# The set of embedding fields looked up by one-hot matmul rather than by gather, extended from three to four

A Trainium2 kernel in raw Bass, reviewed for correctness before it was run.

## The reference

~~~python
import numpy as np
import jax
import jax.numpy as jnp
def _softmax(x, axis=-1):
    return jax.nn.softmax(x, axis=axis)
def _gelu(x):
    return jax.nn.gelu(x, approximate=True)
def _silu(x):
    return jax.nn.silu(x)
def _sigmoid(x):
    return jax.nn.sigmoid(x)
def _layernorm(x, axis=-1, eps=1e-05):
    m = jnp.mean(x, axis=axis, keepdims=True)
    v = jnp.var(x, axis=axis, keepdims=True)
    return (x - m) / jnp.sqrt(v + eps)
def _scatter_add(tgt, idx, src, axis=0):
    return tgt.at[idx].add(src)
def _segment_sum(src, seg, n):
    return jax.ops.segment_sum(src, seg, n)
kernel_name = 'mk_dlrm_tower_d1_rec_r8_61515e'
def setup_inputs(seed: int=0):
    np.random.seed(seed)
    _w = jnp.asarray
    def _rec_inputs():
        import jax
        import jax.numpy as jnp
        _tk = jax.random.key(seed)
        ids = jnp.stack([jax.random.randint(jax.random.fold_in(_tk, 200 + f), (512,), 0, v, jnp.int32) for f, v in enumerate([1000, 1250, 125000, 12500, 1250, 1250, 1250, 1250, 1250, 1000, 1250, 12500, 1000, 1250, 12500, 12500, 1000, 1000, 12500, 1000, 12500, 12500, 1000, 12500, 1250, 1000])], axis=1)
        tbl_0 = 0.05 * jax.random.normal(jax.random.fold_in(_tk, 500 + 0), (1000, 128), jnp.float32)
        tbl_1 = 0.05 * jax.random.normal(jax.random.fold_in(_tk, 500 + 1), (1250, 128), jnp.float32)
        tbl_2 = 0.05 * jax.random.normal(jax.random.fold_in(_tk, 500 + 2), (125000, 128), jnp.float32)
        tbl_3 = 0.05 * jax.random.normal(jax.random.fold_in(_tk, 500 + 3), (12500, 128), jnp.float32)
        tbl_4 = 0.05 * jax.random.normal(jax.random.fold_in(_tk, 500 + 4), (1250, 128), jnp.float32)
        tbl_5 = 0.05 * jax.random.normal(jax.random.fold_in(_tk, 500 + 5), (1250, 128), jnp.float32)
        tbl_6 = 0.05 * jax.random.normal(jax.random.fold_in(_tk, 500 + 6), (1250, 128), jnp.float32)
        tbl_7 = 0.05 * jax.random.normal(jax.random.fold_in(_tk, 500 + 7), (1250, 128), jnp.float32)
        tbl_8 = 0.05 * jax.random.normal(jax.random.fold_in(_tk, 500 + 8), (1250, 128), jnp.float32)
        tbl_9 = 0.05 * jax.random.normal(jax.random.fold_in(_tk, 500 + 9), (1000, 128), jnp.float32)
        tbl_10 = 0.05 * jax.random.normal(jax.random.fold_in(_tk, 500 + 10), (1250, 128), jnp.float32)
        tbl_11 = 0.05 * jax.random.normal(jax.random.fold_in(_tk, 500 + 11), (12500, 128), jnp.float32)
        tbl_12 = 0.05 * jax.random.normal(jax.random.fold_in(_tk, 500 + 12), (1000, 128), jnp.float32)
        tbl_13 = 0.05 * jax.random.normal(jax.random.fold_in(_tk, 500 + 13), (1250, 128), jnp.float32)
        tbl_14 = 0.05 * jax.random.normal(jax.random.fold_in(_tk, 500 + 14), (12500, 128), jnp.float32)
        tbl_15 = 0.05 * jax.random.normal(jax.random.fold_in(_tk, 500 + 15), (12500, 128), jnp.float32)
        tbl_16 = 0.05 * jax.random.normal(jax.random.fold_in(_tk, 500 + 16), (1000, 128), jnp.float32)
        tbl_17 = 0.05 * jax.random.normal(jax.random.fold_in(_tk, 500 + 17), (1000, 128), jnp.float32)
        tbl_18 = 0.05 * jax.random.normal(jax.random.fold_in(_tk, 500 + 18), (12500, 128), jnp.float32)
        tbl_19 = 0.05 * jax.random.normal(jax.random.fold_in(_tk, 500 + 19), (1000, 128), jnp.float32)
        tbl_20 = 0.05 * jax.random.normal(jax.random.fold_in(_tk, 500 + 20), (12500, 128), jnp.float32)
        tbl_21 = 0.05 * jax.random.normal(jax.random.fold_in(_tk, 500 + 21), (12500, 128), jnp.float32)
        tbl_22 = 0.05 * jax.random.normal(jax.random.fold_in(_tk, 500 + 22), (1000, 128), jnp.float32)
        tbl_23 = 0.05 * jax.random.normal(jax.random.fold_in(_tk, 500 + 23), (12500, 128), jnp.float32)
        tbl_24 = 0.05 * jax.random.normal(jax.random.fold_in(_tk, 500 + 24), (1250, 128), jnp.float32)
        tbl_25 = 0.05 * jax.random.normal(jax.random.fold_in(_tk, 500 + 25), (1000, 128), jnp.float32)
        _rk = jax.random.fold_in(_tk, 7)
        r_dense_proj = -0.000520686 + 1.00062 * jax.random.normal(jax.random.fold_in(_rk, 101), (512, 128), jnp.float32)
        W_top1 = 0.0405887 * jax.random.normal(jax.random.fold_in(_tk, 801), (607, 512), jnp.float32)
        W_top2 = 0.0441942 * jax.random.normal(jax.random.fold_in(_tk, 802), (512, 256), jnp.float32)
        W_top3 = 0.0625 * jax.random.normal(jax.random.fold_in(_tk, 803), (256, 1), jnp.float32)
        b_top1 = jnp.zeros((512,), jnp.float32)
        b_top2 = jnp.zeros((256,), jnp.float32)
        return (r_dense_proj, ids, tbl_0, tbl_1, tbl_2, tbl_3, tbl_4, tbl_5, tbl_6, tbl_7, tbl_8, tbl_9, tbl_10, tbl_11, tbl_12, tbl_13, tbl_14, tbl_15, tbl_16, tbl_17, tbl_18, tbl_19, tbl_20, tbl_21, tbl_22, tbl_23, tbl_24, tbl_25, W_top1, b_top1, W_top2, b_top2, W_top3)
    r_dense_proj, ids, tbl_0, tbl_1, tbl_2, tbl_3, tbl_4, tbl_5, tbl_6, tbl_7, tbl_8, tbl_9, tbl_10, tbl_11, tbl_12, tbl_13, tbl_14, tbl_15, tbl_16, tbl_17, tbl_18, tbl_19, tbl_20, tbl_21, tbl_22, tbl_23, tbl_24, tbl_25, W_top1, b_top1, W_top2, b_top2, W_top3 = _rec_inputs()
    def _L0_rec_setup():
        import jax, jax.numpy as jnp
        import numpy as np
        key = jax.random.key(seed)
        k1, k2 = jax.random.split(key)
        B, N_SPARSE, D = (2048, 26, 128)
        dense_proj = jax.random.normal(k1, (B, D), dtype=jnp.float32)
        sparse_embs = jax.random.normal(k2, (B, N_SPARSE, D), dtype=jnp.float32)
        return {'dense_proj': dense_proj, 'sparse_embs': sparse_embs}
    _L0_rec_all = _L0_rec_setup()
    _L0_rec_in = {k: v for k, v in _L0_rec_all.items() if k in ()}
    del _L0_rec_all
    return {'r_dense_proj': r_dense_proj, 'ids': ids, 'tbl_0': tbl_0, 'tbl_1': tbl_1, 'tbl_2': tbl_2, 'tbl_3': tbl_3, 'tbl_4': tbl_4, 'tbl_5': tbl_5, 'tbl_6': tbl_6, 'tbl_7': tbl_7, 'tbl_8': tbl_8, 'tbl_9': tbl_9, 'tbl_10': tbl_10, 'tbl_11': tbl_11, 'tbl_12': tbl_12, 'tbl_13': tbl_13, 'tbl_14': tbl_14, 'tbl_15': tbl_15, 'tbl_16': tbl_16, 'tbl_17': tbl_17, 'tbl_18': tbl_18, 'tbl_19': tbl_19, 'tbl_20': tbl_20, 'tbl_21': tbl_21, 'tbl_22': tbl_22, 'tbl_23': tbl_23, 'tbl_24': tbl_24, 'tbl_25': tbl_25, 'W_top1': W_top1, 'b_top1': b_top1, 'W_top2': W_top2, 'b_top2': b_top2, 'W_top3': W_top3}
def reference(r_dense_proj, ids, tbl_0, tbl_1, tbl_2, tbl_3, tbl_4, tbl_5, tbl_6, tbl_7, tbl_8, tbl_9, tbl_10, tbl_11, tbl_12, tbl_13, tbl_14, tbl_15, tbl_16, tbl_17, tbl_18, tbl_19, tbl_20, tbl_21, tbl_22, tbl_23, tbl_24, tbl_25, W_top1, b_top1, W_top2, b_top2, W_top3):
    import jax
    import jax.numpy as jnp
    def _L0_rec_ref(dense_proj, sparse_embs):
        import jax, jax.numpy as jnp
        import numpy as np
        all_vecs = jnp.concatenate([dense_proj[:, None, :], sparse_embs], axis=1)
        n = all_vecs.shape[1]
        interactions = jnp.einsum('bnd,bmd->bnm', all_vecs, all_vecs)
        rows, cols = np.triu_indices(n, k=1)
        interact_flat = interactions[:, rows, cols]
        return jnp.concatenate([dense_proj, interact_flat], axis=1)
    e = jnp.stack([tbl_0[ids[:, 0]], tbl_1[ids[:, 1]], tbl_2[ids[:, 2]], tbl_3[ids[:, 3]], tbl_4[ids[:, 4]], tbl_5[ids[:, 5]], tbl_6[ids[:, 6]], tbl_7[ids[:, 7]], tbl_8[ids[:, 8]], tbl_9[ids[:, 9]], tbl_10[ids[:, 10]], tbl_11[ids[:, 11]], tbl_12[ids[:, 12]], tbl_13[ids[:, 13]], tbl_14[ids[:, 14]], tbl_15[ids[:, 15]], tbl_16[ids[:, 16]], tbl_17[ids[:, 17]], tbl_18[ids[:, 18]], tbl_19[ids[:, 19]], tbl_20[ids[:, 20]], tbl_21[ids[:, 21]], tbl_22[ids[:, 22]], tbl_23[ids[:, 23]], tbl_24[ids[:, 24]], tbl_25[ids[:, 25]]], axis=1)
    z = _L0_rec_ref(r_dense_proj, e)
    z = z.reshape(z.shape[0], -1)
    h = jnp.concatenate([z, r_dense_proj], axis=1)
    h = jnp.maximum(h @ W_top1 + b_top1, 0.0)
    h = jnp.maximum(h @ W_top2 + b_top2, 0.0)
    y = h @ W_top3
    return y
_drawn_inputs = setup_inputs
def setup_inputs(seed=0):
    import zlib
    import numpy as np
    out = dict(_drawn_inputs(seed))
    spreads = {'b_top1': (0.0, 0.1), 'b_top2': (0.0, 0.1)}
    factors = {}
    for name, (base, spread) in spreads.items():
        noise = np.random.default_rng([zlib.crc32(name.encode()), seed]).standard_normal(out[name].shape)
        drawn = base * np.exp(spread * noise) if base else spread * noise
        out[name] = jnp.asarray(drawn.astype(out[name].dtype))
    for name, factor in factors.items():
        out[name] = (out[name] * factor).astype(out[name].dtype)
    return out
~~~

## The kernel before

This version passed the check below.

~~~python
import concourse.bass as bass
from concourse import mybir
from contextlib import ExitStack
def dlrm_tower(nc, dense, ids, ids_t, tables, w1, b1, w2, b2, w3, y_out):
    fp32 = mybir.dt.float32
    int32 = mybir.dt.int32
    ALU = mybir.AluOpType
    ACT = mybir.ActivationFunctionType
    P = 128
    B, D = dense.shape
    F = len(tables)
    NV = F + 1
    H1, H2 = w2.shape
    TILES = B // P
    OC1, OC2 = H1 // P, H2 // P
    PAIRS = NV * (NV - 1) // 2
    HOT = [17, 20, 23]
    HOT_STEP = HOT[1] - HOT[0]
    ROWS = tables[HOT[0] - 1].shape[0]
    PC = 8
    RP = ROWS // PC
    assert all(tables[v - 1].shape[0] == ROWS for v in HOT) and RP * PC == ROWS and RP <= P
    ORDER = [v for v in range(F, -1, -1) if v not in HOT]
    UNITS = [ORDER[i:i + 4] for i in range(0, len(ORDER), 4)]
    NU = len(UNITS)
    HEAD_UNITS = 3
    HEAD_FROM = min(UNITS[HEAD_UNITS - 1])
    assert NU % 2 == 0
    SLOTS = 32
    QUAD = P // SLOTS
    CH = -(-NV // QUAD)
    SPAN = 128
    RQ = 1024 // SPAN
    FILLS = P // QUAD // RQ
    FILLED = FILLS // 2
    DVE_SAMPLES, ACT_SAMPLES = (0, 1), (2, 3)
    def pair_row(n, m):
        return D + n * NV - n * (n + 1) // 2 + m - n - 1
    ids_v = ids.rearrange("(t p) f -> t p f", p=P)
    dense_v = dense.rearrange("(t p) d -> t p d", p=P)
    ctx = ExitStack()
    with ctx:
        def sb(name, shape, dt=fp32):
            return ctx.enter_context(nc.sbuf_tensor(name, shape, dt))
        def pb(name, shape):
            return ctx.enter_context(nc.psum_tensor(name, shape, fp32))
        def sem(name):
            return ctx.enter_context(nc.semaphore(name))
        ident = sb("ident", [P, P])
        idx = sb("idx", [P, F], int32)
        vecs = sb("vecs", [P, NV, D])
        xT = sb("xT", [P, P, SLOTS])
        denseT = sb("denseT", [P, P])
        gram = sb("gram", [P, CH, P])
        w1p = sb("w1p", [P, CH, H1])
        w1d = sb("w1d", [P, 2, H1])
        w2s = sb("w2s", [P, OC1, H2])
        w3s = sb("w3s", [P, OC2])
        b1s = sb("b1s", [P, OC1])
        b2s = sb("b2s", [P, OC2])
        h1 = sb("h1", [P, OC1, P])
        h2 = sb("h2", [P, OC2, P])
        y_row = sb("y_row", [1, B])
        hot_ids = sb("hot_ids", [P, len(HOT), B], int32)
        hot_table = sb("hot_table", [RP, len(HOT), PC, D])
        row_int = sb("row_int", [P, PC], int32)
        row_no = sb("row_no", [P, PC])
        one_hot = sb("one_hot", [RP, len(HOT), PC, B])
        hotT = sb("hotT", [P, B, len(HOT)])
        ps_t = [pb(f"ps_t{i}", [P, 4, P]) for i in range(2)]
        ps_g = [pb(f"ps_g{i}", [P, RQ, SPAN]) for i in range(2)]
        ps_m = [pb(f"ps_m{i}", [P, 4, P]) for i in range(2)]
        ps_h1 = [ps_m[o // 2][:, o % 2, :] for o in range(OC1)]
        ps_h2 = [ps_m[o][:, 2, :] for o in range(OC2)]
        ps_y = ps_m[0][0:1, 3, :]
        ps_hot = [ps_g[j // 2][:, j % 2 * 4:j % 2 * 4 + 4, :].rearrange("p a b -> p (a b)") for j in range(len(HOT))]
        w1p_zeroed = sem("w1p_zeroed")
        xT_zeroed = sem("xT_zeroed")
        ident_zero = sem("ident_zero")
        ident_ready = sem("ident_ready")
        rows_counted = sem("rows_counted")
        row_no_ready = sem("row_no_ready")
        idx_head_in = sem("idx_head_in")
        idx_rest_in = sem("idx_rest_in")
        dense_in = sem("dense_in")
        gathers_begun = sem("gathers_begun")
        gathered = [sem(f"gathered{k}") for k in range(NU)]
        hot_ids_in = [sem(f"hot_ids_in{j}") for j in range(len(HOT))]
        hot_table_in = [sem(f"hot_table_in{j}") for j in range(len(HOT))]
        one_hot_ready = sem("one_hot_ready")
        hot_sums = sem("hot_sums")
        hot_moved = sem("hot_moved")
        hot_placed = sem("hot_placed")
        w1d_in = sem("w1d_in")
        w1d_added = sem("w1d_added")
        w1p_in = sem("w1p_in")
        w2_in = sem("w2_in")
        bias_in = sem("bias_in")
        transposed = sem("transposed")
        xT_dve = sem("xT_dve")
        xT_act = sem("xT_act")
        dots = [sem(f"dots{r}") for r in range(2)]
        gram_dve = [sem(f"gram_dve{r}") for r in range(2)]
        gram_act = [sem(f"gram_act{r}") for r in range(2)]
        h1_sums = [sem(f"h1_sums{i}") for i in range(2)]
        h1_dve = sem("h1_dve")
        h1_act = sem("h1_act")
        h2_sums = sem("h2_sums")
        h2_dve = sem("h2_dve")
        h2_act = sem("h2_act")
        y_sums = sem("y_sums")
        y_copied = sem("y_copied")
        y_stored = sem("y_stored")
        def evacuate_unit(copy, k):
            vs = UNITS[k]
            a = 0
            while a < len(vs):
                e = a + 1
                while e < len(vs) and vs[e] == vs[e - 1] - 1:
                    e += 1
                lo = len(vs) - e
                src = ps_t[k % 2][:, lo:lo + e - a, :].rearrange("p v b -> p b v")
                last = copy(xT[:, :, vs[e - 1]:vs[a] + 1], src)
                a = e
            return last
        def evacuate_gram(copy, i, samples):
            for s in samples:
                own = ps_g[i % 2][SLOTS * s:SLOTS * (s + 1), :, 0:QUAD * QUAD * CH]
                own = own.rearrange("p q (s c g) -> p s g c q", s=QUAD, g=QUAD)[:, s]
                for g in range(QUAD):
                    dst = gram[SLOTS * g:SLOTS * (g + 1), :, i * RQ * QUAD:(i + 1) * RQ * QUAD]
                    dst = dst.rearrange("p c (q s) -> p s c q", s=QUAD)[:, s]
                    last = copy(dst, own[:, g])
            return last
        def wait(eng, signal, value):
            if not isinstance(value, int) or value > 0:
                eng.wait_ge(signal, value)
        block = ctx.enter_context(nc.Block())
        @block.sync
        def _(sp):
            def load_idx_head(t):
                sp.dma_start(idx[:, HEAD_FROM - 1:F], ids_v[t][:, HEAD_FROM - 1:F]).then_inc(idx_head_in, 16)
            def load_idx_rest(t):
                sp.dma_start(idx[:, 0:HEAD_FROM - 1], ids_v[t][:, 0:HEAD_FROM - 1]).then_inc(idx_rest_in, 16)
            def load_dense(t):
                sp.dma_start(vecs[:, 0, :], dense_v[t]).then_inc(dense_in, 16)
            load_idx_head(0)
            for j, v in enumerate(HOT):
                sp.dma_start(hot_ids[:, j, :], ids_t[v - 1:v, :].to_broadcast([P, B])).then_inc(hot_ids_in[j], 16)
                sp.dma_start(hot_table[:, j, :, :], tables[v - 1].rearrange("(p c) d -> p c d", c=PC)
                             ).then_inc(hot_table_in[j], 16)
                if j == 0:
                    load_idx_rest(0)
            load_dense(0)
            sp.dma_start(w1d[:, 0, :], w1[0:D, :]).then_inc(w1d_in, 16)
            sp.dma_start(w1d[:, 1, :], w1[D + PAIRS:D + PAIRS + D, :]).then_inc(w1d_in, 16)
            with nc.allow_non_contiguous_dma(reason="biases and the last layer, once, under 2 KB each"):
                sp.dma_start(b1s[:, :], b1.rearrange("(c p) -> p c", p=P)).then_inc(bias_in, 16)
                sp.dma_start(b2s[:, :], b2.rearrange("(c p) -> p c", p=P)).then_inc(bias_in, 16)
                sp.dma_start(w2s[:, :, :], w2.rearrange("(c p) n -> p c n", p=P)).then_inc(w2_in, 16)
                sp.dma_start(w3s[:, :], w3.rearrange("(c p) o -> p (c o)", p=P)).then_inc(w2_in, 16)
            sp.wait_ge(w1p_zeroed, 1)
            for n in range(F):
                p0 = SLOTS * (n % QUAD) + n + 1
                sp.dma_start(w1p[p0:p0 + F - n, n // QUAD, :],
                             w1[pair_row(n, n + 1):pair_row(n, F) + 1, :]).then_inc(w1p_in, 16)
            for t in range(1, TILES):
                sp.wait_ge(transposed, NU * (t - 1) + HEAD_UNITS)
                load_idx_head(t)
                sp.wait_ge(transposed, NU * t)
                load_idx_rest(t)
                load_dense(t)
            sp.wait_ge(y_copied, TILES)
            sp.dma_start(y_out.rearrange("b o -> o b"), y_row[:, :]).then_inc(y_stored, 16)
            sp.wait_ge(y_stored, 16)
        @block.gpsimd
        def _(pool):
            nc.gpsimd.memset(ident[:], 0.0).then_inc(ident_zero, 1)
            nc.gpsimd.iota(row_int[:], pattern=[[1, PC]], base=0, channel_multiplier=PC).then_inc(rows_counted, 1)
            pool.wait_ge(ident_zero, 1)
            nc.gpsimd.affine_select(out=ident[:], in_=ident[:], compare_op=ALU.not_equal, fill=1.0, base=0,
                                    pattern=[[-1, P]], channel_multiplier=1).then_inc(ident_ready, 1)
            def gather_tile(t):
                for k in range(NU):
                    if k == 0:
                        pool.wait_ge(idx_head_in, 16 * (t + 1))
                        pool.sem_inc(gathers_begun, 1)
                    if k == HEAD_UNITS:
                        pool.wait_ge(idx_rest_in, 16 * (t + 1))
                        pool.sem_inc(gathers_begun, 1)
                    for v in UNITS[k]:
                        if v > 0:
                            nc.gpsimd.indirect_dma_start(
                                vecs[:, v, :], None, tables[v - 1],
                                bass.IndirectOffsetOnAxis(ap=idx[:, v - 1:v].bitcast(mybir.dt.uint32), axis=0),
                            ).then_inc(gathered[k], 16)
            gather_tile(0)
            with pool.Fori(1, TILES) as t:
                gather_tile(t)
        @block.tensor
        def _(pe):
            xT_moved = [xT_dve, xT_act]
            def look_up(j):
                pe.wait_ge(hot_table_in[j], 16)
                for c in range(PC):
                    pe.wait_ge(one_hot_ready, PC * j + c + 1)
                    last = nc.tensor.matmul(ps_hot[j], hot_table[:, j, c, :], one_hot[:, j, c, :],
                                            start=(c == 0), stop=(c == PC - 1))
                last.then_inc(hot_sums, 1)
            def transpose_unit(t, k):
                pe.wait_ge(gathered[k], 16 * len([v for v in UNITS[k] if v > 0]) * (t + 1))
                if 0 in UNITS[k]:
                    pe.wait_ge(dense_in, 16 * (t + 1))
                wait(pe, xT_moved[k % 2], (NU // 2) * t + k // 2)
                for i, v in enumerate(reversed(UNITS[k])):
                    last = nc.tensor.matmul(ps_t[k % 2][:, i, :], vecs[:, v, :], ident[:], start=True, stop=True,
                                            is_transpose=True)
                last.then_inc(transposed, 1)
            def dot_products(t):
                pe.wait_ge(xT_dve, (NU // 2) * (t + 1))
                pe.wait_ge(xT_act, (NU // 2) * (t + 1))
                pe.wait_ge(hot_placed, t + 1)
                for i in range(FILLS):
                    wait(pe, gram_dve[i % 2], FILLED * t + i // 2)
                    wait(pe, gram_act[i % 2], FILLED * t + i // 2)
                    for q in range(RQ):
                        b = (i * RQ + q) * QUAD
                        m = xT[:, b:b + QUAD, :].rearrange("p b s -> p (b s)")
                        n = xT[:, b:b + QUAD, 0:CH * QUAD]
                        last = nc.tensor.matmul(ps_g[i % 2][:, q, 0:QUAD * QUAD * CH], m, n, start=True, stop=True)
                    last.then_inc(dots[i % 2], 1)
            def h1_add(w, x, start=False, stop=False):
                for o in range(OC1):
                    last = nc.tensor.matmul(ps_h1[o], w[:, o * P:(o + 1) * P], x, start=start and o % 2 == 0,
                                            stop=stop and o % 2 == 1, skip_group_check=True)
                    if stop and o % 2 == 1:
                        last.then_inc(h1_sums[o // 2], 1)
            def layer1(t):
                pe.wait_ge(w1d_added, 1)
                wait(pe, y_copied, t)
                h1_add(w1d[:, 0, :], denseT[:], start=True)
                pe.wait_ge(w1p_in, 16 * F)
                for r in range(2):
                    pe.wait_ge(gram_dve[r], FILLED * (t + 1))
                    pe.wait_ge(gram_act[r], FILLED * (t + 1))
                for c in range(CH):
                    h1_add(w1p[:, c, :], gram[:, c, :], stop=(c == CH - 1))
            def layer2(t):
                pe.wait_ge(w2_in, 32)
                pe.wait_ge(h1_dve, t + 1)
                pe.wait_ge(h1_act, t + 1)
                for c in range(OC1):
                    for o in range(OC2):
                        last = nc.tensor.matmul(ps_h2[o], w2s[:, c, o * P:(o + 1) * P], h1[:, c, :],
                                                start=(c == 0), stop=(c == OC1 - 1))
                last.then_inc(h2_sums, 1)
            def layer3(t):
                pe.wait_ge(h2_dve, t + 1)
                pe.wait_ge(h2_act, t + 1)
                for c in range(OC2):
                    last = nc.tensor.matmul(ps_y, w3s[:, c:c + 1], h2[:, c, :], start=(c == 0), stop=(c == OC2 - 1))
                last.then_inc(y_sums, 1)
            def tile(t, then_next):
                for k in range(HEAD_UNITS, NU):
                    transpose_unit(t, k)
                dot_products(t)
                layer1(t)
                if then_next:
                    transpose_unit(t + 1, 0)
                    transpose_unit(t + 1, 1)
                layer2(t)
                if then_next:
                    transpose_unit(t + 1, 2)
                layer3(t)
            pe.wait_ge(ident_ready, 1)
            for j in range(len(HOT)):
                look_up(j)
                transpose_unit(0, j)
            pe.wait_ge(hot_moved, len(HOT))
            tile(0, True)
            with pe.Fori(1, TILES - 1) as t:
                tile(t, True)
            tile(TILES - 1, False)
        @block.vector
        def _(dve):
            copy = nc.vector.tensor_copy
            def build_one_hot(j):
                dve.wait_ge(hot_ids_in[j], 16)
                for c in range(PC):
                    nc.vector.tensor_scalar(one_hot[:, j, c, :], hot_ids[0:RP, j, :], row_no[0:RP, c:c + 1], None,
                                            ALU.is_equal).then_inc(one_hot_ready, 1)
            def move_units(t, first, end):
                for k in range(first, end):
                    if k % 2 == 0:
                        dve.wait_ge(transposed, NU * t + k + 1)
                        evacuate_unit(copy, k).then_inc(xT_dve, 1)
            def move_gram(t):
                for i in range(FILLS):
                    dve.wait_ge(dots[i % 2], FILLED * t + i // 2 + 1)
                    evacuate_gram(copy, i, DVE_SAMPLES).then_inc(gram_dve[i % 2], 1)
            def tile(t, then_next):
                move_units(t, HEAD_UNITS, NU)
                move_gram(t)
                dve.wait_ge(h1_sums[0], t + 1)
                for o in range(2):
                    last = nc.vector.tensor_scalar(h1[:, o, :], ps_h1[o], b1s[:, o:o + 1], 0.0, ALU.add, ALU.max)
                last.then_inc(h1_dve, 1)
                if then_next:
                    move_units(t + 1, 0, 2)
                dve.wait_ge(h2_sums, t + 1)
                nc.vector.tensor_scalar(h2[:, 0, :], ps_h2[0], b2s[:, 0:1], 0.0, ALU.add, ALU.max).then_inc(h2_dve, 1)
                if then_next:
                    move_units(t + 1, 2, HEAD_UNITS)
                dve.wait_ge(y_sums, t + 1)
                copy(y_row[:, bass.ts(t, P)], ps_y).then_inc(y_copied, 1)
            nc.vector.memset(xT[:, :, NV:SLOTS], 0.0).then_inc(xT_zeroed, 1)
            dve.wait_ge(rows_counted, 1)
            copy(row_no[:], row_int[:]).then_inc(row_no_ready, 1)
            dve.wait_ge(row_no_ready, 1)
            for j in range(len(HOT)):
                build_one_hot(j)
                if j == 0:
                    nc.vector.memset(w1p[:], 0.0).then_inc(w1p_zeroed, 1)
                move_units(0, j, j + 1)
            dve.wait_ge(w1d_in, 32)
            nc.vector.tensor_tensor(w1d[:, 0, :], w1d[:, 0, :], w1d[:, 1, :], ALU.add).then_inc(w1d_added, 1)
            dve.wait_ge(bias_in, 32)
            tile(0, True)
            with dve.Fori(1, TILES - 1) as t:
                tile(t, True)
            tile(TILES - 1, False)
        @block.scalar
        def _(act):
            copy = nc.scalar.copy
            def place_hot(t):
                copy(xT[:, :, HOT[0]:HOT[-1] + 1:HOT_STEP], hotT[:, bass.ts(t, P), :]).then_inc(hot_placed, 1)
            def move_units(t, first, end):
                for k in range(first, end):
                    if k % 2 == 1:
                        act.wait_ge(transposed, NU * t + k + 1)
                        if k == NU - 1:
                            copy(denseT[:], ps_t[k % 2][:, 0, :])
                        evacuate_unit(copy, k).then_inc(xT_act, 1)
            def move_gram(t):
                for i in range(FILLS):
                    act.wait_ge(dots[i % 2], FILLED * t + i // 2 + 1)
                    evacuate_gram(copy, i, ACT_SAMPLES).then_inc(gram_act[i % 2], 1)
            def tile(t, then_next):
                move_units(t, HEAD_UNITS, NU)
                move_gram(t)
                act.wait_ge(h1_sums[1], t + 1)
                for o in range(2, OC1):
                    last = nc.scalar.activation(h1[:, o, :], ps_h1[o], ACT.Relu, bias=b1s[:, o:o + 1])
                last.then_inc(h1_act, 1)
                if then_next:
                    move_units(t + 1, 0, 2)
                act.wait_ge(h2_sums, t + 1)
                nc.scalar.activation(h2[:, 1, :], ps_h2[1], ACT.Relu, bias=b2s[:, 1:2]).then_inc(h2_act, 1)
                if then_next:
                    move_units(t + 1, 2, HEAD_UNITS)
                    place_hot(t + 1)
            act.wait_ge(xT_zeroed, 1)
            for j in range(len(HOT)):
                act.wait_ge(hot_sums, j + 1)
                copy(hotT[:, :, j], ps_hot[j]).then_inc(hot_moved, 1)
                move_units(0, j, j + 1)
            act.wait_ge(hot_moved, len(HOT))
            place_hot(0)
            act.wait_ge(bias_in, 32)
            tile(0, True)
            with act.Fori(1, TILES - 1) as t:
                tile(t, True)
            tile(TILES - 1, False)
def kernel(**inputs):
    import numpy as np
    import concourse.bacc as bacc
    from concourse.bass_utils import run_bass_kernel_spmd
    nc = bacc.Bacc("TRN2", target_bir_lowering=False, num_devices=1)
    fields = inputs["ids"].shape[1]
    names = ["r_dense_proj", "ids"] + [f"tbl_{i}" for i in range(fields)]
    names += ["W_top1", "b_top1", "W_top2", "b_top2", "W_top3"]
    arrays, aps = {}, {}
    for name in names:
        a = np.ascontiguousarray(inputs[name])
        arrays[f"in_{name}"] = a
        aps[name] = nc.dram_tensor(f"in_{name}", a.shape, mybir.dt.from_np(a.dtype), kind="ExternalInput").ap()
    arrays["in_ids_t"] = np.ascontiguousarray(np.asarray(inputs["ids"]).T)
    ids_t = nc.dram_tensor("in_ids_t", arrays["in_ids_t"].shape, mybir.dt.from_np(arrays["in_ids_t"].dtype),
                           kind="ExternalInput").ap()
    batch = inputs["ids"].shape[0]
    y = nc.dram_tensor("y", (batch, 1), mybir.dt.float32, kind="ExternalOutput").ap()
    dlrm_tower(nc, aps["r_dense_proj"], aps["ids"], ids_t, [aps[f"tbl_{i}"] for i in range(fields)],
               aps["W_top1"], aps["b_top1"], aps["W_top2"], aps["b_top2"], aps["W_top3"], y)
    result = run_bass_kernel_spmd(nc, [arrays], core_ids=[0])
    return result.results[0]["y"]
~~~

## The change

Four of the 1000-row tables (fields 17, 20, 23 and 26) are now looked up on TensorE with a one-hot matrix instead of by indirect DMA. Each lookup covers the whole batch once, at the start, and `place_hot` copies a tile's share into `xT`. Field 26 continues the step of three, so one strided copy still places all the hot columns. Every tile then issues one gather fewer.

~~~diff
--- before.py
+++ after.py
@@ -13,9 +13,9 @@
     H1, H2 = w2.shape
     TILES = B // P
     OC1, OC2 = H1 // P, H2 // P
     PAIRS = NV * (NV - 1) // 2
-    HOT = [17, 20, 23]
+    HOT = [17, 20, 23, 26]
     HOT_STEP = HOT[1] - HOT[0]
     ROWS = tables[HOT[0] - 1].shape[0]
     PC = 8
     RP = ROWS // PC
~~~

## The check

The check is the build for the chip, then a run in the instruction-level simulator with its race detector on. The run must end, and the outputs must be finite and agree with the reference within bounds. The ways it can end:

A. it passes
B. a data race: two accesses to the same memory (SBUF, PSUM or DRAM) that nothing orders, a PSUM bank conflict among them
C. a semaphore race: a wait that different increments can meet, or an increment or clear that is not ordered with a wait and can change what the wait sees
D. deadlock or hang: instructions wait on each other for ever, whether the build finds the cycle, the simulator stops, or the run times out
E. NaN or inf turns up in an output or on the way
F. wrong values: finite, but they differ from the reference by more than the check allows
G. a read of memory that was never written or still holds another tile's data, or an access out of bounds
H. the build refuses the kernel: no space, an operand or instruction that the hardware rules do not allow, or a check of the builder such as low-precision accumulation
I. the chip stops the program with an error

## The review, before the run

**Shapes that follow from the list.** `HOT` names tables 16, 19, 22 and 25, all with 1000 rows, so the `ROWS` assertion holds with `RP` = 125. `ORDER` falls from 24 to 23 entries. The units are [25,24,22,21], [19,18,16,15], [14..11], [10..7], [6..3], [2,1,0]. `NU` stays 6 and even, and `HEAD_FROM` becomes 11. The short last unit is safe: reversed, it puts v = 0 at index 0, where the `denseT` copy reads, and `lo` uses `len(vs)`.

**Space.** `one_hot` grows to 64 KiB per partition and `hot_table` to 16 KiB. `hot_ids` and `hotT` are 8 KiB each. The total is about 157 KiB, which fits. PSUM uses 2 + 4 + 2 banks. `ps_hot[3]` is `ps_g[1][:, 4:8, :]`, a bank of its own, and `pe.wait_ge(hot_moved, len(HOT))` guards its reuse by the Gram products.

**Placement.** The slice `17:27:3` gives 17, 20, 23, 26. That is four columns, matching `hotT`, and clear of the zeroed columns 27..31. Safe.

**Start-up lookup counts.** `one_hot_ready` reaches 32 and `look_up(3)` waits for 32. `hot_sums` and `hot_moved` reach 4. No cycle appears: unit 3's gather needs only `idx_rest_in`, which is loaded early.

**Least trusted place: the prologue loops against `HEAD_UNITS`.** PE runs `for j in range(len(HOT)): look_up(j); transpose_unit(0, j)`. DVE and ACT run `move_units(0, j, j + 1)` over the same range. These loops used `len(HOT)` = 3 as if it were `HEAD_UNITS`, which is still 3. With four hot fields the prologue also handles unit 3. `tile(0, True)` then starts at `range(HEAD_UNITS, NU)` and handles unit 3 again.

PE trace for tile 0:
- T(0,0), T(0,1), T(0,2) and T(0,3) bring `transposed` to 4. The last one writes `ps_t[1]`.
- PE waits `hot_moved >= 4`, then enters `tile(0)` and issues T(0,3) again into `ps_t[1]`.
- The guard on that repeat is `xT_act >= 3*0 + 3//2 = 1`, which unit 1's copy already met. `gathered[3]` is met too.

ACT trace for j = 3:
- It copies `hotT`, which raises `hot_moved` to 4.
- It waits `transposed >= 4`, then `evacuate_unit(copy, 3)` reads `ps_t[1]` and raises `xT_act` to 2.

Nothing makes the second T(0,3) wait for that copy. The `hot_moved` increment comes before the copy, and the required `xT_act` value is 1, not 2. The PE write and the ACT read of one PSUM bank are therefore unordered. They also overlap in time: whichever of `hot_moved` = 4 and `transposed` = 4 arrives last releases both engines together. Equal data does not excuse this, since the Trainium skill's PSUM page counts a TensorE write beside a ScalarE access in one bank and quadrant as a collision.

**Knock-on effects.** `transposed` now runs one ahead for the rest of the kernel.
- DVE's wait for unit 4, `transposed >= 5`, is met by the repeat of T(0,3). DVE can read `ps_t[0]` while T(0,4) writes it, or still take unit 2's data.
- ACT's wait for unit 5, `transposed >= 6`, is met by T(0,4).
- SP's `transposed >= NU * t` passes before T(0,5). `load_dense(1)` can then overwrite `vecs[:, 0, :]` while it is still needed.

Values would be wrong as well, but the unordered `ps_t[1]` access comes first.

**Hang.** Counts run ahead of their waits, never behind, so no wait starves.

**Semaphore races.** `transposed` is raised only by PE, and `xT_act` and `hot_moved` only by ACT, each in order.

**Uninitialised reads.** Both `ps_t` banks are fully written before any early read, so stale data is finite.

Chances: A 2%, B 90%, C 1%, D 2%, E 0.5%, F 3%, G 0.5%, H 1%, I 0%.

Forecast: B.

## The result

The version failed with a data race.

~~~text
PsumBankConflict: PSUM bank conflict (core 0): PE WRITE(ps_t1) and the earlier Activation READ(ps_t1) both use PSUM bank 1, partitions 0-31, and nothing orders them: the earlier instruction is Activation instruction #7 and engine PE is only synchronized with Activation instructions through #6. Two engines may not access one 2048-byte PSUM bank within the same 32-partition quadrant at the same time, reads included and whether or not their bytes overlap (here partitions 0-127 on Activation and 0-127 on PE): the bank is one single-ported RAM per partition and the hardware does not arbitrate. On trn2 the NEFF runs to completion and NRT reports TRAINIUM_NC_ERROR_TYPE_PSUM_COLLISION (NRT_EXEC_COMPLETED_WITH_ERR, code 1004), a colliding read can return corrupted data and a colliding Activation or DVE write is mostly dropped; measured for every pairing of a PE write, an Activation read or write and a DVE read or write in one block, clean across quadrants and across banks. Order the two with a semaphore wait, or put them on different banks. (neuron-cc's scheduler fences such pairs, in a pass concourse does not run; Tile serializes the accesses to each PSUM bank.)
Prior Instruction I-1020 : ACT TensorCopy wait:S[transposed]>=4 out=[dt.float32@xT_set+7:[[4096, 128], [32, 128], [1, 4]]] in=[dt.float32@ps_t1_set:[[512, 128], [1, 128], [128, 4]]]  update:S[xT_act]++1
Current Instruction I-369 :  PE Matmult wait:S[xT_act]>=1 out=[dt.float32@ps_t1_set:[[512, 128], [1, 128]]] in=[dt.float32@ident_set:[[128, 128], [1, 128]], dt.float32@vecs_set+896:[[3456, 128], [1, 128]]] start_tensor_calc=True stop_tensor_calc=True is_transpose=True tile_size=(128, 128) tile_position=(0, 0) 
~~~

## The repair

A later version passed the same check. Against the failing version:

~~~diff
--- before.py
+++ after.py
@@ -25,6 +25,7 @@
     NU = len(UNITS)
     HEAD_UNITS = 3
     HEAD_FROM = min(UNITS[HEAD_UNITS - 1])
+    HEAD_AFTER = [[0, 1], [2]] + [[] for _ in HOT[2:]]
     assert NU % 2 == 0
     SLOTS = 32
     QUAD = P // SLOTS
@@ -275,7 +276,8 @@
             pe.wait_ge(ident_ready, 1)
             for j in range(len(HOT)):
                 look_up(j)
-                transpose_unit(0, j)
+                for k in HEAD_AFTER[j]:
+                    transpose_unit(0, k)
             pe.wait_ge(hot_moved, len(HOT))
             tile(0, True)
             with pe.Fori(1, TILES - 1) as t:
@@ -321,7 +323,8 @@
                 build_one_hot(j)
                 if j == 0:
                     nc.vector.memset(w1p[:], 0.0).then_inc(w1p_zeroed, 1)
-                move_units(0, j, j + 1)
+                for k in HEAD_AFTER[j]:
+                    move_units(0, k, k + 1)
             dve.wait_ge(w1d_in, 32)
             nc.vector.tensor_tensor(w1d[:, 0, :], w1d[:, 0, :], w1d[:, 1, :], ALU.add).then_inc(w1d_added, 1)
             dve.wait_ge(bias_in, 32)
@@ -363,7 +366,8 @@
             for j in range(len(HOT)):
                 act.wait_ge(hot_sums, j + 1)
                 copy(hotT[:, :, j], ps_hot[j]).then_inc(hot_moved, 1)
-                move_units(0, j, j + 1)
+                for k in HEAD_AFTER[j]:
+                    move_units(0, k, k + 1)
             act.wait_ge(hot_moved, len(HOT))
             place_hot(0)
             act.wait_ge(bias_in, 32)
~~~

## Which parts matter

Each of these was run through the same check:

- only the part of the repair at lines 28 to 28 (from `assert NU % 2 == 0`) of the failing version: failed with a data race, as before
- the repair without its part at lines 278 to 278 (from `transpose_unit(0, j)`) of the failing version: deadlocked ("DeadlockException: Deadlock detected! / simulate(): machine quiescent with 52 timeline(s) still parked — deadlock: /   core 0 I-1016: parked on SemWait { wait: SyncWait { sync_type: semaphore, id: 125, ant_name: Some("hot_sums"), wait_mode: sem_ge_imm, wait_value: Some(3), wait_reg: None }, receive_overhead_ns: 8 }")
- the repair without its part at lines 324 to 324 (from `move_units(0, j, j + 1)`) of the failing version: passed the check
- the repair without its part at lines 366 to 366 (from `move_units(0, j, j + 1)`) of the failing version: failed with a data race ("RaceCondition: Single-core race (core 0) / WRITE(xT) without proper synchronization with prior op WRITE(xT) which is Activation instruction #7, but this WRITE is only synchronized with Activation instructions through #6. / Prior Instruction I-1014 : ACT TensorCopy wait:S[transposed]>=4 out=[dt.float32@xT_set+7:[[4096, 128], [32, 128], [1, 4]]] in=[dt.float32@ps_t1_set:[[512, 128], [1, 128], [128, 4]]]  update:S[xT_act]++1")

## Why

**The fault.** `HOT` has two jobs in the failing version. It lists the fields looked up by matmul, and its length is the trip count of three prologue loops: `for j in range(len(HOT)):` on PE, DVE and ACT. Inside them, `transpose_unit(0, j)` and `move_units(0, j, j + 1)` use `j` as a unit number. With three hot fields this covered units 0 to 2, which is `HEAD_UNITS` = 3. With four it also covers unit 3. `HEAD_UNITS` stays 3, so `tile(0, True)` starts again at unit 3.

**How the message arises.** On PE, prologue trip j = 3 transposes unit 3 into `ps_t[1]`, which brings `transposed` to 4. `pe.wait_ge(hot_moved, len(HOT))` follows, then the first trip of `for k in range(HEAD_UNITS, NU)` writes `ps_t[1]` again. Its guard is `(NU // 2) * t + k // 2` = 3·0 + 1 = 1, the printed `xT_act>=1`. Unit 1's copy already met that value.

ACT instructions in the prologue count out as follows:
- j = 0: one `hotT` copy (#1).
- j = 1: a `hotT` copy (#2) and two copies for unit 1, whose fields 19, 18 and 16, 15 form two runs (#3, #4).
- j = 2: a `hotT` copy (#5).
- j = 3: a `hotT` copy (#6) and the copy of unit 3 (#7).

`hot_moved` = 4 orders PE behind #6 and no further. #7 reads `ps_t1` and writes `xT_set+7`, that is, columns 7 to 10. The PE instruction reads `vecs_set+896`, which is v = 7, the first field of unit 3 reversed. Nothing orders these two.

**The repair.** With four hot fields `HEAD_AFTER` is [[0, 1], [2], [], []]. The prologue then handles units 0, 1 and 2 once each, whatever the length of `HOT` from two up, and `tile` takes over at 3. Each unit is transposed and moved once per tile, so `transposed` and `xT_act` match the formulas in their waits again. This is a cure, not a silenced check.

**Which lines matter.**
- The `HEAD_AFTER` definition alone changes nothing; that run failed as before.
- The ACT line is needed. Without it, ACT moves unit 3 in the prologue and again in `tile(0, True)`. The run reports two unordered writes of `xT`, the earlier being the unit 3 copy. The later instruction is not printed. By the code only ACT's unit 3 copies write columns 7 to 10, and the next of these is the repeat in `tile(0, True)`.
- The PE line is needed beside the other two. Without it the run deadlocked. In DVE's order, the unit 2 move (`transposed` at least 3) stands in trip j = 1, before `build_one_hot(2)`. In PE's order, `look_up(2)` (`one_hot_ready` at least 17) stands before `transpose_unit(0, 2)`, the third increment. Each waits for the other, and ACT parks on `hot_sums` at least 3, as printed.
- The DVE line has nothing to do with the fault. Without it the run passed. DVE moves even units only, so its j = 3 trip never moved anything.

**Not settled.** Changing PE and ACT to skip `j >= HEAD_UNITS`, with the old one-unit-per-lookup order, would by the code remove the duplicate; not run. Moving unit 1 ahead to the first lookup looks like scheduling only; not run separately. The further damage from `transposed` running one ahead follows from the code, but no run reached it.

## On a chip

It could do harm on a chip. The Trainium skill's PSUM page says a TensorE write and a ScalarE read of one bank and quadrant at the same time are not arbitrated: the run ends with status 1004 and the read can return wrong data. That the two accesses would coincide in time on a chip is not shown; the code only shows that nothing keeps them apart.

## The review in hindsight

The forecast was right. The deciding step was noticing that the prologue loops "used `len(HOT)` = 3 as if it were `HEAD_UNITS`", then working out the repeat's guard: "the required `xT_act` value is 1, not 2". It also placed the `hot_moved` increment before the unit 3 copy, which is exactly the #6 against #7 of the tool's message. The space, placement and PSUM claims are borne out by the repaired version, which keeps four hot fields and passes.

One gap is real. The review said that `tile(0, True)` "handles unit 3 again", but of the repeats it followed only PE's second write. ACT's two evacuations write the same `xT` columns 7 to 10, and the run without the ACT part of the repair shows that as a race of its own. Its claim that one event "releases both engines together" was not needed: the check objects to missing order, whether or not the two accesses coincide.

## What to carry to other kernels

When a list grows, look up every use of its length and ask whether the loop counts that list or something that merely had the same size. If a prologue hands over to a steady loop, check that its last unit and the loop's first unit meet exactly, on every engine. Waits computed from a unit's number assume that the unit is handled once: a repeat passes its own guard and puts later counts one ahead. When fixing such an interleaving, change the engines that wait on one another together, for a partly moved order can deadlock.
